# A change to a kernel

A Trainium2 kernel in Tile. Each change is traced through the code before it is run; then its result is given, and at the end why.

## The inputs

From the reference program:

~~~python
kernel_name = 'mk_gnn_ffn_d2_gnn_r16_b8f389'
~~~

The reference program's inputs, by name, type and shape:

~~~text
x: float32 [3125, 256]
src: int32 [100000]
dst: int32 [100000]
edge_weight: float32 [100000]
L0_gnn_weight: float32 [5, 256, 256]
L0_gnn_w_ih: float32 [768, 256]
L0_gnn_w_hh: float32 [768, 256]
L0_gnn_b_ih: float32 [768]
L0_gnn_b_hh: float32 [768]
L0_ffn_W1: float32 [256, 1024]
L0_ffn_b1: float32 [1024]
L0_ffn_Wg: float32 [1024, 8]
L0_ffn_bg: float32 [8]
L0_ffn_Wd: float32 [8, 1024, 256]
L0_ffn_bd: float32 [8, 256]
L1_gnn_W: float32 [8, 256, 32]
L1_gnn_a: float32 [8, 160]
L1_ffn_gate_w: float32 [256, 16]
L1_ffn_gate_b: float32 [16]
L1_ffn_w1: float32 [16, 256, 512]
L1_ffn_b1: float32 [16, 512]
L1_ffn_w2: float32 [16, 512, 256]
L1_ffn_b2: float32 [16, 256]
L1_ffn_gamma: float32 [256]
L1_ffn_beta: float32 [256]
~~~

## The kernel

This version passes the check below. Parts that the changes do not touch are left out, as marked.

~~~python
from contextlib import ExitStack
import concourse.bass as bass
import concourse.tile as tile
from concourse import mybir
from concourse._compat import with_exitstack
F32 = mybir.dt.float32
F32R = mybir.dt.float32r
BF = mybir.dt.bfloat16
I32 = mybir.dt.int32
AF = mybir.ActivationFunctionType
ALU = mybir.AluOpType
AX = mybir.AxisListType
PSUM = bass.MemoryType.PSUM
DRAM = bass.MemoryType.DRAM
SYNC = lambda: mybir.DependencyInfo(mybir.DependencyClass.Sync, mybir.DependencyReason.DATA)
P = 128
# ... lines 17 to 19 left out
NT = 25
NP = NT * P
# ... lines 22 to 24 left out
NCS = 832
NSL = NCS * P
# ... lines 27 to 33 left out
HEADS = 8
HD = D // HEADS
R = D + HEADS
BIG = 1.0e30
GEXP = 8
HID = 1024
KH = HID // P
MT0 = 32
MEXP = 16
# ... lines 43 to 46 left out
NI = 2 * NT
# ... lines 48 to 64 left out
def ln_stats(nc, pool, xt, n):
    st = pool.tile([P, n, 6], F32, name=f"ln_st{n}")
    mv = pool.tile([P, n, 2], F32, name=f"ln_mv{n}")
    rs = pool.tile([P, n], F32, name=f"ln_rs{n}")
# ... lines 69 to 75 left out
def ln_rows(nc, pool, xt, out, n):
    mv, rs = ln_stats(nc, pool, xt, n)
    for t in range(n):
        nc.vector.tensor_scalar(out[:, t], xt[:, t], mv[:, t, 0:1], rs[:, t:t + 1], op0=ALU.subtract, op1=ALU.mult)
def tables(keep,tc,dram,src_c,dst_c,w_c,src_r,tab,rec,ident,loads,first,also):
    nc=tc.nc
    st=ExitStack()
    cp=st.enter_context(tc.tile_pool(name="tc_",bufs=1))
# ... lines 84 to 92 left out
    before=cp.tile([P,P],F32,name="before")
    nc.vector.tensor_scalar(before,ti,0.0,None,op0=ALU.is_gt)
# ... lines 95 to 111 left out
    with tc.tile_pool(name="tp0",bufs=1) as tp:
# ... lines 113 to 147 left out
    wk=st.enter_context(tc.tile_pool(name="twk",bufs=2))
    pa=st.enter_context(tc.tile_pool(name="tpa",bufs=2,space=PSUM))
    ended=[]
    def adjacency():
# ... lines 152 to 158 left out
        def sums(k,same,nxt):
            b=k//8
            if k%8==0: B[b,"s"]=pa.tile([P,16,3],F32,name="sums")
            for i in range(2):
                ops=[(same[j][:,(2+i)*P:(3+i)*P],2*k+j) for j in range(i,2)]
# ... lines 164 to 215 left out
    def onehots(pool,c0,n,na,hi):
        lo=pool.tile([P,n,P],BF,name="lo")
# ... lines 218 to 229 left out
    def counts(first):
        with tc.tile_pool(name="tcn",bufs=3) as cn:
            ops=[]
            for c0 in range(0,NC,8):
                yield
                if c0%16==0: hi=cn.tile([P,16,NT],BF,name="hi")
                lo=onehots(cn,c0,8,5,None if c0%16 else hi)
                yield
                for a in ops: nc.tensor.matmul(*a[:3],start=(a[3]==0),stop=(a[3]==NC-1))
                ops=[(tot,lo[:,i],hi[:,c0%16+i],c0+i) for i in range(8)]
# ... lines 240 to 243 left out
    def bases():
        with tc.tile_pool(name="tb",bufs=1) as tb:
# ... lines 246 to 261 left out
    slot=cp.tile([P,NC],F32,name="slot")
    cnt2=cp.tile([P,NC],F32,name="cnt2")
    f=lambda t: t.rearrange("p n c -> p (n c)")
    def ranks(rk,p1,also):
        def lows(lo,c0,a,b):
            nc.vector.tensor_tensor(lo[:,a:b],niob[:,None,:].to_broadcast([P,b-a,P]),nlo[:,c0+a:c0+b,None].to_broadcast([P,b-a,P]),ALU.is_equal)
        def begin(b):
            c0=b*16
            lo=rk.tile([P,16,P],BF,name="lo"); hi=rk.tile([P,16,NT],BF,name="hi",bufs=3)
# ... lines 271 to 301 left out
        def finish(b,g,ct,hi):
            c0=b*16
# ... lines 304 to 316 left out
        for b in range(NBT):
            c0=b*16
            lo,hi=nxt.pop(0)
# ... lines 320 to 377 left out
    with tc.manual_schedule(engines={mybir.EngineType.PE,mybir.EngineType.DVE}):
        next(pairs,None)
        with gpr, tc.tile_pool(name="gprp",bufs=2,space=PSUM) as prp:
# ... lines 381 to 384 left out
        with tc.tile_pool(name="gno",bufs=2) as pre, tc.tile_pool(name="rwk",bufs=2) as rk, tc.tile_pool(name="tps",bufs=1,space=PSUM) as p1:
# ... lines 386 to 405 left out
class Gated:
    def __init__(self,tc,st,dram,x,wT,wihT,whhT,bih,bhh,ident):
        self.tc,self.st,self.ident=tc,st,ident
# ... lines 409 to 434 left out
    def norms(self,pre,psum):
        nc,hT,Hh,Hl=self.tc.nc,self.hT,self.Hh,self.Hl
        G={}
        def apply(t):
            xt,mv,rs=G[t//5]; i=t%5
# ... lines 440 to 462 left out
    def run(self,tab,order,x1,xn1):
        tc,nc,st,hT,Hh,Hl,vd,ident,x3=self.tc,self.tc.nc,self.st,self.hT,self.Hh,self.Hl,self.vd,self.ident,self.x3
# ... lines 465 to 492 left out
        def make_gates(l,c0,wd,pa):
            cs=slice(c0,c0+wd)
            S={}
# ... lines 496 to 504 left out
            def prod(o,ih,hh):
                ps=pp.tile([P,512],F32,name="pg",bufs=3)
                ops=[]
# ... lines 508 to 530 left out
            def last():
                t0=c0//P; n=(NT if c0+wd>=N else (c0+wd)//P)-t0
                sv=gx.tile([P,4,6],F32,name="sv",bufs=1); mv=gx.tile([P,4,2],F32,name="mv",bufs=1); rs=gx.tile([P,4],F32,name="rs",bufs=1)
# ... lines 534 to 547 left out
                nc.vector.tensor_scalar_add(rs[:,0:n],mv[:,0:n,1],1e-5)
                nc.scalar.activation(rs[:,0:n],rs[:,0:n],AF.Sqrt)
                nc.vector.reciprocal(rs[:,0:n],rs[:,0:n])
                for i in range(0,n,2):
                    m=min(2,n-i)
                    o=gx.tile([P,512],F32,name="d")[:,0:m*D].rearrange("p (m d) -> p m d",m=m)
                    for j in range(m):
                        nc.vector.tensor_scalar(o[:,j],xr[i//2][:,j],mv[:,i+j,0:1],rs[:,i+j:i+j+1],op0=ALU.subtract,op1=ALU.mult)
                    nc.gpsimd.dma_start(xn13[:,t0+i:t0+i+m],o)
                    yield
            def gen():
# ... lines 559 to 562 left out
                for j in range(KF):
                    r,d=S["new",j]
# ... lines 565 to 569 left out
        def advance(n=1):
            for _ in range(n):
                while live:
                    try: next(live[0]); break
                    except StopIteration: live.pop(0)
        for l in range(LAYERS):
            wv=weights(vd[l])
            for ci,(c0,wd) in enumerate(CH):
                cs=slice(c0,c0+wd)
                pa=[pp.tile([P,512],F32,name=f"pa{j}") for j in range(KF)]
                for t0,nb in BL:
# ... lines 581 to 586 left out
                    nc.scalar.copy(ah,af)
                    nc.vector.tensor_tensor(at,af,ah.bitcast(F32),ALU.subtract)
                    for i in range(nb):
                        s=t0+i
                        if l and ci==0 and s%2==0:
# ... lines 592 to 598 left out
                if ci==0:
                    while live: advance()
                    split(nc,*V,wv)
                live.append(make_gates(l,c0,wd,pa))
        while live: advance()
class Dispatch:
    def __init__(self,tc,name,pool,dram,E,SC,TC,MT,spare):
# ... lines 606 to 608 left out
        self.xid=dram.tile([NK*P*P,1],I32,name=f"xid{name}")
# ... lines 610 to 614 left out
        self.before=pool.tile([P,P],BF,name=f"be{name}")
        nc.vector.tensor_scalar(self.before,ti,0.0,None,op0=ALU.is_gt)
        self.ones=pool.tile([P,P],BF,name=f"on{name}"); nc.vector.memset(self.ones,1.0)
# ... lines 618 to 622 left out
    def add(self,fw,pp,oh,ids):
        nc,tc,E=self.tc.nc,self.tc,self.E
        n=oh.shape[1]; bc=[P,n,E]
        ob=fw.tile([P,8,E],BF,name="ob")[:,0:n]; nc.vector.tensor_copy(ob,oh)
# ... lines 627 to 629 left out
        nc.tensor.matmul(f(pr[:,1]),self.ones,f(ob),start=True,stop=True)
        at=fw.tile([P,8,E],F32,name="at")[:,0:n]
        nc.vector.tensor_tensor(at,pr[:,0],self.off[:,None,:].to_broadcast(bc),ALU.add)
# ... lines 633 to 646 left out
    def finish(self,fa,pp,pool):
# ... lines 648 to 667 left out
        nc.vector.tensor_tensor(ge,mf[:,:,None].to_broadcast(bm),inc[:,None,0:E-1].to_broadcast(bm),ALU.is_ge)
        ef=fa.tile([P,MT],F32,name="ef"); nc.vector.tensor_reduce(ef,ge,AX.X,ALU.add)
        eid=pool.tile([P,MT],I32,name=f"eid{self.name}"); nc.vector.tensor_copy(eid,ef)
        nc.vector.tensor_mul(ge,ge,nf[:,None,0:E-1].to_broadcast(bm))
        jf=fa.tile([P,MT],F32,name="jf"); nc.vector.tensor_reduce(jf,ge,AX.X,ALU.add)
        nc.vector.tensor_sub(jf,mf,jf)
        col=fa.tile([P,MT],F32,name="col")
        nc.vector.tensor_scalar(jf,jf,float(TC),None,op0=ALU.mult)
        nc.vector.scalar_tensor_tensor(col,ef,float(SC),jf,op0=ALU.mult,op1=ALU.add)
# ... lines 677 to 680 left out
        nc.vector.tensor_sub(own,own,col)
        nc.vector.tensor_mul(own,own,far)
        nc.vector.tensor_add(col,col,own)
        cc=fa.tile([P,MT,TC],F32,name="cc")
        for c in range(TC): nc.vector.tensor_scalar(cc[:,:,c],col,float(c),None,op0=ALU.add)
        ps=pp.tile([P,MT*TC],F32,name="pi_",bufs=1)
        for k in range(NK):
            o=fa.tile([P,MT*TC],F32,name="oc",bufs=2)
            nc.vector.tensor_scalar(o,cc.rearrange("p m c -> p (m c)"),pf[:,k:k+1],None,op0=ALU.is_equal)
# ... lines 690 to 693 left out
def ffn0(tc,xn,W1,b1,Wg,bg,Wd,bd,yt,pall,ident,down,dram,beside):
# ... lines 695 to 697 left out
    hd=dram.tile([NP,HID],F32,name="hd")
    xn3=xn.rearrange("(t p) d -> p t d",p=P)
    hd3=hd.rearrange("(t p) d -> p t d",p=P)
    Wdh=fp.tile([P,GEXP,KH,D],F32R,name="Wdh"); Wdl=fp.tile([P,GEXP,KH,D],F32R,name="Wdl")
    with tc.tile_pool(name="f1c",bufs=1,reuse_waits="tile") as fc:
# ... lines 703 to 705 left out
      nc.gpsimd.dma_start(bgb,bg[None,:].to_broadcast([P,GEXP]))
      nc.vector.memset(wg,0.0)
      nc.gpsimd.dma_start(wg[:,:,0:GEXP],Wg.rearrange("(k p) f -> p k f",p=P))
      with tc.tile_pool(name="f1",bufs=2,reuse_waits="tile") as fw, tc.tile_pool(name="f1p",bufs=2,space=PSUM,reuse_waits="tile") as pp:
# ... lines 710 to 713 left out
        dp=Dispatch(tc,"f0",fp,dram,GEXP,25,1,MT0,NP)
# ... lines 715 to 720 left out
        def experts():
# ... lines 722 to 727 left out
            nc.scalar.copy(bh,bt); nc.vector.tensor_copy(bdr[0:32],bh[0:32])
# ... lines 729 to 740 left out
        def rest(t0,nt,wd,HT,lg,g0):
# ... lines 742 to 745 left out
            ls=fw.tile([P,256],F32,name="ls"); nc.scalar.copy(ls[:,0:wd],pl[:,0:wd])
            yield
            for i in range(nt):
                hr=fw.tile([P,HID],F32,name="hr")
                for h in range(2):
                    ps=pp.tile([P,512],F32,name="th",bufs=2)
                    for o in range(4): nc.tensor.transpose(ps[:,o*P:(o+1)*P],HT[:,h*4+o,i*P:(i+1)*P],ident)
# ... lines 753 to 755 left out
                if i==0:
                    for q in range(nt): nc.tensor.transpose(pl[:,256+q*P:256+(q+1)*P],ls[:,q*P:(q+1)*P],ident)
                    nc.vector.tensor_reduce(lg[:,t0-g0:t0-g0+nt],pl[:,256:256+wd].rearrange("p (t j e) -> p t e j",j=4,e=32)[:,:,0:GEXP],AX.X,ALU.add)
        def picks(g0,gn,lg):
            bc=[P,gn,GEXP]
            nc.vector.tensor_add(lg,lg,bgb[:,None,:].to_broadcast(bc))
            tp=fw.tile([P,8],F32,name="top")[:,0:gn]
            nc.vector.tensor_reduce(tp,lg,AX.X,ALU.max)
            nc.vector.tensor_sub(lg,lg,tp[:,:,None].to_broadcast(bc))
            nc.scalar.activation(lg,lg,AF.Exp)
            nc.vector.tensor_reduce(tp,lg,AX.X,ALU.add)
            nc.vector.reciprocal(tp,tp)
            nc.vector.tensor_mul(lg,lg,tp[:,:,None].to_broadcast(bc))
# ... lines 769 to 774 left out
        def columns(c):
# ... lines 776 to 780 left out
            for k in range(KF):
                for i in range(nt): nc.tensor.transpose(ps[:,k,i*P:(i+1)*P],xr[:,i,k*P:(k+1)*P],ident)
# ... lines 783 to 786 left out
        for c,(t0,nt,g0,gn) in enumerate(chunks):
# ... lines 788 to 791 left out
            for o in range(KH):
# ... lines 793 to 797 left out
                nc.scalar.activation(HT[:,o,0:wd],ps,AF.Gelu,bias=b1c[:,o:o+1])
                if o: next(tail,None)
                if o in (0,3,6): next(more,None)
# ... lines 801 to 808 left out
    with tc.tile_pool(name="f2a",bufs=1,reuse_waits="tile") as fa, tc.tile_pool(name="f2ap",bufs=1,space=PSUM,reuse_waits="tile") as pp:
# ... lines 810 to 812 left out
        nc.vector.tensor_scalar(oh40,eid[0:BR],rowe,None,op0=ALU.is_equal)
        nc.vector.tensor_scalar_min(idg,ids,float(NP-1))
    ysc=[]
    with tc.tile_pool(name="f2",bufs=2,reuse_waits="tile") as fw, tc.tile_pool(name="f2p",bufs=2,space=PSUM,reuse_waits="tile") as pp:
        aside=beside()
        def rows(m):
            hr=fw.tile([P,HID],F32,name="hr",bufs=4)
            nc.gpsimd.indirect_dma_start(out=hr,out_offset=None,in_=hd[:,:],in_offset=bass.IndirectOffsetOnAxis(ap=idg[:,m:m+1],axis=0))
            Hh=fw.tile([P,KH,P],F32R,name="Hh",bufs=3); Hl=fw.tile([P,KH,P],F32R,name="Hl",bufs=3)
            ps=pp.tile([P,KH,P],F32,name="tp")
            for o in range(KH): nc.tensor.transpose(ps[:,o],hr[:,o*P:(o+1)*P],ident)
# ... lines 824 to 827 left out
        for m in range(MT0):
            Hh,Hl,v=nxt.pop(0)
            if m+1<MT0: nxt.append(rows(m+1))
            next(aside,None); next(aside,None)
            py=pp.tile([P,D],F32,name="py")
            dy=lambda t,k: t[:,bass.ds(v,1),k].rearrange("p a d -> p (a d)")
            nc.tensor.matmul(py,oh40[:,m:m+1].to_broadcast([BR,P]),bdr,start=True,stop=False)
# ... lines 835 to 841 left out
            if ysc: tc.declare_no_dep(q.ins,group="f0y",reason="each place has its own row")
# ... lines 843 to 847 left out
class Nodes:
# ... lines 849 to 852 left out
    def setup(self):
        tc,nc=self.tc,self.tc.nc
        with tc.tile_pool(name="np0",bufs=1,reuse_waits="tile") as pool:
# ... lines 856 to 859 left out
            for i in range(3):
                nc.scalar.dma_start(coef[:,i],self.a[None,:,i*HD:(i+1)*HD].to_broadcast([P,HEADS,HD]))
            nc.scalar.dma_start(self.a5h.rearrange("p (h o) -> p h o",o=HD),self.a[None,:,4*HD:5*HD].to_broadcast([P,HEADS,HD]))
# ... lines 863 to 875 left out
    def run(self,x1,yt,ysc,pall,x2,tab_d,hs_hi,hs_lo,ident):
# ... lines 877 to 879 left out
        with tc.tile_pool(name="n1",bufs=2,reuse_waits="tile") as fw, tc.tile_pool(name="n1p",bufs=3,space=PSUM,reuse_waits="tile") as pp:
            def rows(t0,n):
# ... lines 882 to 888 left out
                mv,rs=ln_stats(nc,fw,x,n)
                nb=fw.tile([P,5],F32,name="nb")
                nc.vector.scalar_tensor_tensor(nb[:,0:n],mv[:,:,0],-1.0,rs,op0=ALU.mult,op1=ALU.mult)
                xn=fw.tile([P,5,D],F32,name="xn")
                for t in range(n):
                    nc.scalar.activation(xn[:,t],x[:,t],AF.Identity,bias=nb[:,t:t+1],scale=rs[:,t:t+1])
                return xn
            G=[(0,1),(1,2),(3,3)]+[(t0,min(5,NT-t0)) for t0 in range(6,NT,5)]
            tiles=[]; X={}
            for g,(t0,n) in enumerate(G): tiles+=[(g,t0,n,t) for t in range(n)]
            def columns(g,t0,n,t):
                if t==0 and g+1<len(G): X[g+1]=rows(*G[g+1])
                ps=pp.tile([P,KF,P],F32,name="tp")
                for k in range(KF): nc.tensor.transpose(ps[:,k],X[g][:,t,k*P:(k+1)*P],ident)
# ... lines 903 to 907 left out
            for i,(g,t0,n,t) in enumerate(tiles):
                xh,xl=nxt
                if i+1<len(tiles): nxt=columns(*tiles[i+1])
                if t==0: row=fw.tile([P,5,R],F32,name="row")
# ... lines 912 to 916 left out
                h=row[:,t,0:D]; s=t0+t
                nc.scalar.copy(h,ph[:,0:D])
                nc.scalar.copy(hs_hi[:,s,0:D],h)
# ... lines 920 to 923 left out
                q=fw.tile([P,HEADS],F32,name="q")
                nc.vector.tensor_reduce(q,pc.rearrange("p (h o) -> p h o",o=HD),AX.X,ALU.add)
                nc.vector.tensor_add(row[:,t,D:R],ph[:,D:R],q)
                ns=fw.tile([P,HEADS],F32,name="ns")
                nc.vector.scalar_tensor_tensor(ns,ph[:,R:R+HEADS],-1.0,q,op0=ALU.mult,op1=ALU.subtract)
                split(nc,hs_hi[:,s,D:R],hs_lo[:,s,D:R],ns)
                if t==n-1: nc.sync.dma_start(td3[:,t0:t0+n],row[:,0:n])
NG = NCS // 2
# ... lines 932 to 937 stand in the diff
        self.tc,self.dram=tc,dram
        iota_p=cp.tile([P,1],F32,name="iota_p")
        it_i=cp.tile([P,1],I32,name="it_i")
        nc.gpsimd.iota(it_i,pattern=[[0,1]],base=0,channel_multiplier=1)
        nc.vector.tensor_copy(iota_p,it_i)
        self.niota_p=cp.tile([P,1],F32,name="niota_p"); nc.vector.tensor_scalar(self.niota_p,iota_p,-1.0,None,op0=ALU.mult)
        row_i=cp.tile([P,P],I32,name="row_i")
        nc.gpsimd.iota(row_i,pattern=[[1,P]],base=0,channel_multiplier=0)
        iota_r=cp.tile([P,P],F32,name="iota_r")
        nc.vector.tensor_copy(iota_r,row_i)
        ones=cp.tile([1,8],F32,name="ones8"); nc.vector.memset(ones,1.0)
        wa=cp.tile([P,2,2,4,32],F32,name="wa")
        self.acol=cp.tile([P,2,2],F32,name="acol"); self.hsel=cp.tile([P,4],F32,name="hsel"); self.g1_a=g1_a
        self.iota_p,self.iota_r,self.ones,self.wa=iota_p,iota_r,ones,wa
        self.c0r=cp.tile([1,NB],F32,name="c0r")
    def weights(self):
        nc,wa,iota_p,g1_a=self.tc.nc,self.wa,self.iota_p,self.g1_a
# ... lines 955 to 961 left out
        for h in range(4):
            nc.vector.tensor_scalar(hsel[:,h:h+1],iota_p,float(h*HD),None,op0=ALU.is_ge)
        for h in range(3):
            nc.vector.tensor_sub(hsel[:,h:h+1],hsel[:,h:h+1],hsel[:,h+1:h+2])
        for kind in range(2):
            for half in range(2):
                for q in range(4):
                    nc.vector.tensor_scalar(wa[:,kind,half,q,8*q+4*half:8*q+4*half+4],hsel,acol[:,kind,half:half+1],None,op0=ALU.mult)
    def setup(self,keep,rec,recw,ident):
# ... lines 971 to 977 stand in the diff
        cbl=dram.tile([NCS],F32,name="cbl")
        ohl=dram.tile([NB,2,P],F32,name="ohl")
        self.til,self.lol,self.rsl,self.esl,self.cfl,self.cbl,self.ohl=til,lol,rsl,esl,cfl,cbl,ohl
        with tc.tile_pool(name="ep",bufs=1,reuse_waits="tile") as ep, tc.tile_pool(name="epp",bufs=2,space=PSUM,reuse_waits="tile") as epp:
            rc=ep.tile([P,NCS],I32,name="rc")
            q=nc.sync.dma_start(rc,rec.rearrange("(p c) t -> p (c t)",p=P))
            for j in recw: tc.add_manual_dep(q.ins,j.name,SYNC(),reason="the edges by source")
            yield
            srf=ep.tile([P,NCS],F32,name="srf")
            self.dsti=keep.tile([P,NCS],I32,name="dsti"); self.lof=keep.tile([P,NCS],F32,name="lof")
            nc.vector.tensor_single_scalar(self.dsti,rc,(1<<SH)-1,op=ALU.bitwise_and)
            lof=self.lof
            self.sources(rc,srf,lof)
            edge=ep.tile([1,P],F32,name="edge_"); nc.vector.memset(edge,-5.0)
            nc.sync.dma_start(lin[None,0:P],edge)
            nc.sync.dma_start(lin[None,NSL+P:NSL+2*P],edge)
            for dst,srct,off in ((lin,srf,P),(lol,lof,0)):
                for b in range(0,NCS,P):
# ... lines 996 to 1002 stand in the diff
        with tc.tile_pool(name="eq",bufs=1,reuse_waits="tile") as ep:
            Q=104; S8=NCS//Q
            cur=ep.tile([Q,S8,P],F32,name="cur")
            nc.sync.dma_start(cur,lin[P:P+NSL].rearrange("(q s p) -> q s p",s=S8,p=P))
            for shift,lt,ct in ((-1,rsl,cfl),(1,esl,cbl)):
                oth=ep.tile([Q,S8,P],F32,name="oth")
                nc.sync.dma_start(oth,lin[P+shift:P+shift+NSL].rearrange("(q s p) -> q s p",s=S8,p=P))
                f=oth
                nc.vector.tensor_tensor(f,cur,oth,ALU.not_equal)
                nc.vector.tensor_scalar_mul(f,f,-BIG)
                lv=lt.rearrange("b (j q h) p -> j q b h p",j=4,q=4)
                for s8 in range(S8):
                    for hf in range(2):
                        nc.sync.dma_start(lv[s8%4,hf*2+s8//4],f[hf::2,s8,None,:].to_broadcast([NB,HEADS,P]))
                    yield
# ... lines 1018 to 1025 stand in the diff
            nc.sync.dma_start(ohl[:,:,:],oh2)
            nc.sync.dma_start(c0r,rsl[:,0,0:1].rearrange("b s -> s b"))
            nc.vector.tensor_scalar(c0r,c0r,0.0,None,op0=ALU.is_equal)
            tf=ep.tile([1,NG],F32,name="tf")
            nc.sync.dma_start(tf,lin[P:P+NSL].rearrange("(g s) -> g s",s=2*P)[:,0:1].rearrange("g s -> s g"))
            nc.vector.tensor_scalar_min(tf,tf,float(NP-1))
            tid=ep.tile([1,NG],I32,name='tid'); nc.vector.tensor_copy(tid,tf)
            nc.vector.tensor_single_scalar(tid,tid,7,op=ALU.logical_shift_right)
            nc.sync.dma_start(til[:,:],tid)
    def sources(self,rc,srf,lof):
# ... lines 1036 to 1039 left out
        nc.vector.tensor_copy(lof,rc)
        neg=rc.bitcast(F32)
        nc.vector.tensor_scalar(neg,srf,float(NP),-1000.0,op0=ALU.is_ge,op1=ALU.mult)
        nc.vector.tensor_add(lof,lof,neg)
    def run(self,rec,tab_d,hs_hi,hs_lo,acc,ident):
        tc,nc,iota_p,iota_r,ones,wa,c0r=self.tc,self.tc.nc,self.iota_p,self.iota_r,self.ones,self.wa,self.c0r
        til,lol,rsl,esl,cfl,cbl,ohl=self.til,self.lol,self.rsl,self.esl,self.cfl,self.cbl,self.ohl
        st=ExitStack()
        cp=st.enter_context(tc.tile_pool(name="ec",bufs=1,reuse_waits="tile"))
        dsti,lof=self.dsti,self.lof
        hdp=st.enter_context(tc.tile_pool(name="hdp",bufs=11,reuse_waits="tile"))
        wk=st.enter_context(tc.tile_pool(name="wk",bufs=2,reuse_waits="tile"))
# ... lines 1052 to 1056 left out
        QC=4
        nc.gpsimd.memset(acc,0.0)
        carry0=cp.tile([1,HEADS,17],F32,name="carry0"); nc.vector.memset(carry0,-BIG)
        blk={}
        perm=lambda ap: ap.rearrange("o (j q h) -> o h q j",j=4,q=4)
        hqj=lambda ap: ap.rearrange("o h (q j) -> o h q j",q=4)
        def loads(k):
            b=blk[k]={"hd":[],"lt":[],"ohT":[],"oh":[],"ab":{},"df":{},"v":{}}
            for nm,l in (("rs",rsl),("es",esl)):
                t=wk.tile([P,P],F32,name=nm,bufs=3)
                nc.sync.dma_start(t,l[k])
                b[nm]=t
            b["cf"]=wk.tile([1,HEADS,17],F32,name="cf",bufs=3)
            b["cb"]=wk.tile([1,HEADS,17],F32,name="cb",bufs=3)
            nc.vector.memset(b["cf"][:,:,0],-BIG)
            nc.vector.memset(b["cb"][:,:,16],-BIG)
            nc.sync.dma_start(b["cf"][:,:,1:17],cfl[None,None,k*BC:(k+1)*BC].to_broadcast([1,HEADS,BC]))
            nc.sync.dma_start(b["cb"][:,:,0:16],cbl[None,None,k*BC:(k+1)*BC].to_broadcast([1,HEADS,BC]))
            b["tid"]=wk.tile([1,GB],I32,name="tid_",bufs=4)
            nc.sync.dma_start(b["tid"],til[:,k*GB:(k+1)*GB])
            if k:
                b["oh1"]=wk.tile([1,2,P],F32,name="oh1",bufs=3)
                nc.sync.dma_start(b["oh1"],ohl[k-1:k])
            b["l32"]=wk.tile([P,4,4,HEADS],F32,name="l32")
        def gathers(k,s):
            b=blk[k]
            t=hdp.tile([P,QC,R],F32,name="hd")
            for c in range(QC):
# ... lines 1085 to 1099 stand in the diff
        def a_hs(k,g):
            b=blk[k]; s,gl=divmod(g,2)
            v=b["v"].pop(g)
            hp=ps_h.tile([P,2,512],F32,name="hp")
            for c in range(2):
                l=b["ohT"][s][:,(gl*2+c)*P:(gl*2+c+1)*P]
                nc.tensor.matmul(hp[:,c,0:R],l,hs_hi[:,bass.ds(v,1)].rearrange("p a r -> p (a r)"),start=True,stop=False)
                nc.tensor.matmul(hp[:,c,0:R],l,hs_lo[:,bass.ds(v,1)].rearrange("p a r -> p (a r)"),start=False,stop=True)
            df=b["df"][g]=wk.tile([P,2,R],F32,name="df",bufs=3)
            nc.vector.tensor_tensor(df,b["hd"][s][:,gl*2:gl*2+2],hp[:,:,0:R],ALU.subtract)
        def a_t(k,g):
            b=blk[k]; df=b["df"].pop(g); s,gl=divmod(g,2)
            dT=ps_t.tile([P,2,2,P],F32,name="dT")
            for c in range(2):
                for half in range(2):
                    nc.tensor.transpose(dT[:,half,c],df[:,c,half*P:(half+1)*P],ident)
            ab=b["ab"][g]=wk.tile([P,2,2,2,P],F32,name="ab",bufs=3)
            nc.scalar.activation(ab[:,0],dT,AF.Abs)
            nc.scalar.activation(ab[:,1],dT,AF.Square)
            nc.scalar.copy(b["l32"][:,gl*2:gl*2+2,s],df[:,:,D:R])
        def a_red(k,q):
            b=blk[k]
            if q==0: b["al"]=ps_a.tile([P,P],F32,name="al")
            al=b["al"]
            for kind in range(2):
                for half in range(2):
                    for j in range(4):
# ... lines 1127 to 1143 stand in the diff
                nc.tensor.matmul(al[32*j:32*j+32,:],b["l32"][:,j].rearrange("p q h -> p (q h)"),ident,start=False,stop=True,
                    tile_position=(0,32*j),skip_group_check=True)
# ... lines 1146 to 1151 stand in the diff
            nc.vector.tensor_tensor_scan(mf,b["rs"],alpha,-BIG,op0=ALU.add,op1=ALU.max)
            yield
            m=ps_m.tile([P,512],F32,name="pm")
# ... lines 1155 to 1198 stand in the diff
            if k:
                b["sc"]=wk.tile([P,HEADS],F32,name="sc")
                nc.scalar.copy(b["sc"],m[:,136:144])
            yield
        def c_start(k):
            if k:
                u=nc.vector.value_load(blk[k-1]["tid"][0:1,GB-1:GB],min_val=0,max_val=NT-1)
                a=acc[:,bass.ds(u,1),0:D].rearrange("p a (h o) -> p (a h) o",o=HD)
                nc.vector.tensor_tensor(a,a,blk[k]["sc"][:,:,None].to_broadcast([P,HEADS,HD]),ALU.mult)
# ... lines 1208 to 1233 stand in the diff
            b=blk[k]
            u=nc.vector.value_load(b["tid"][0:1,g:g+1],min_val=0,max_val=NT-1)
            a=acc[:,bass.ds(u,1)].rearrange("p a r -> p (a r)")
            nc.vector.tensor_tensor(a,a,b["ag"],ALU.add)
        LAG=2*GB
        def at(f,t,n=GB):
            if 0<=t<NB*n: f(*divmod(t,n))
        with tc.manual_schedule(engines={mybir.EngineType.PE,mybir.EngineType.DVE,mybir.EngineType.Activation}):
            part=iter(())
            for t in range(NB*GB+LAG+1):
                k,g=divmod(t,GB); q=t//2
                if t==0:
                    loads(0); loads(1)
                    for i in range(2): at(gathers,i,4)
                    rows(0,0); rows(0,1); a_id(0,0)
# ... lines 1249 to 1266 stand in the diff
                    at(c_oh,c//2+1,4); at(c_lo,c//2,4)
        st.close()
def ffn1(ctx,tc,x3,xn,y0,gw,gb,w1,b1,w2,b2,gamma,beta,out,ident,down,dram):
    nc=tc.nc
    st=ExitStack()
    fp=st.enter_context(tc.tile_pool(name="qp",bufs=1,reuse_waits="tile"))
    xnd=dram.tile([NP,D],F32,name="xnd"); xnd3=xnd.rearrange("(t p) d -> p t d",p=P)
    yt=dram.tile([2*NP+MT1*TS,D],F32,name="yt1"); yt3=yt[0:2*NP,:].rearrange("(k t p) d -> p k t d",p=P,k=2)
    gam=fp.tile([P,D],F32,name="gam"); bet=fp.tile([P,D],F32,name="bet")
    nc.scalar.dma_start(gam,gamma[None,:].to_broadcast([P,D])); nc.scalar.dma_start(bet,beta[None,:].to_broadcast([P,D]))
# ... lines 1277 to 1281 left out
    fc=st.enter_context(tc.tile_pool(name="qc",bufs=1,reuse_waits="tile"))
    with tc.tile_pool(name="qw",bufs=2,reuse_waits="tile") as fw:
        gwt=fc.tile([P,KF,32],F32,name="gwt"); nc.vector.memset(gwt,0.0); nc.scalar.dma_start(gwt[:,:,0:MEXP],gw.rearrange("(k p) f -> p k f",p=P))
        gbb=fc.tile([P,MEXP],F32,name="gbb"); nc.scalar.dma_start(gbb,gb[None,:].to_broadcast([P,MEXP]))
# ... lines 1286 to 1288 left out
        before=fc.tile([P,P],BF,name="be1"); nc.vector.tensor_scalar(before,ti,0.0,None,op0=ALU.is_gt)
        ones=fc.tile([P,P],BF,name="on1"); nc.vector.memset(ones,1.0)
# ... lines 1291 to 1298 left out
        with tc.tile_pool(name="qp1",bufs=2,space=PSUM,reuse_waits="tile") as pp:
            bc=[P,NT,MEXP]
            lg=fw.tile(bc,F32,name="lg",bufs=1)
            for runs in ([(0,4),(4,4),(8,4),(12,4)],[(16,3),(19,3),(22,3)]):
# ... lines 1303 to 1305 left out
                for t0,n in runs:
                    xT=fw.tile([P,KF,4*P],F32,name="xT",bufs=4)
                    for k in range(KF):
                        ps=pp.tile([P,4*P],F32,name="tp")
                        for i in range(n): nc.tensor.transpose(ps[:,i*P:(i+1)*P],xn[:,t0+i,k*P:(k+1)*P],ident)
                        if k: nc.vector.tensor_copy(xT[:,k,0:n*P],ps[:,0:n*P])
                        else: nc.scalar.copy(xT[:,k,0:n*P],ps[:,0:n*P])
# ... lines 1313 to 1316 left out
                ls=fw.tile([P,4*P],F32,name="ls"); nc.scalar.copy(ls[0:R,0:n0*P],pl[0:R,0:n0*P])
                for i in range(n0):
                    ps=pp.tile([P,4*P],F32,name="tp")
                    nc.tensor.transpose(ps[:,0:R],ls[0:R,i*P:(i+1)*P],ident[0:R,0:R])
                    t0=runs[0][0]+i
                    nc.vector.tensor_tensor(lg[:,t0:t0+n0*(len(runs)-1)+1:n0],ps[:,0:R].rearrange("p (j e) -> p j e",e=32)[:,:,0:MEXP],
                        gbb[:,None,:].to_broadcast([P,len(runs),MEXP]),ALU.add)
            oh1,m1=first_max(nc,fc,"fa",lg,down,NT,MEXP)
            nc.vector.scalar_tensor_tensor(lg,oh1,-BIG,lg,op0=ALU.mult,op1=ALU.add)
            oh2,m2=first_max(nc,fc,"fb",lg,down,NT,MEXP)
            ob=fw.tile([P,NI,MEXP],BF,name="ob",bufs=1)
            nc.scalar.copy(ob[:,0:NT],oh1); nc.scalar.copy(ob[:,NT:NI],oh2)
# ... lines 1329 to 1333 left out
            for h in range(2):
                nc.tensor.matmul(f(pr[h]),before,f(ob[:,h*HF:(h+1)*HF]),start=True,stop=True)
                nc.tensor.matmul(f(pr[2+h]),ones,f(ob[:,h*HF:(h+1)*HF]),start=True,stop=True)
                nc.scalar.copy(cum[:,:,1+h*HF:1+(h+1)*HF].rearrange("p e t -> p t e"),pr[2+h])
# ... lines 1338 to 1348 left out
            nc.vector.tensor_tensor(acc,acc,exc[:,:,None].to_broadcast([P,MEXP,NI+1]),ALU.add)
# ... lines 1350 to 1358 left out
            hi=fw.tile([P,NI],F32,name="hi",bufs=1); lo=fw.tile([P,NI],F32,name="lo1",bufs=1)
            nc.vector.tensor_copy(hi,hi_i); nc.vector.tensor_copy(lo,sli)
            pid=pp.tile([P,NS],F32,name="pl",bufs=1)
            for c0 in range(0,NI,10):
                ol=fw.tile([P,10,P],F32,name="ol"); orr=fw.tile([P,10,NS],F32,name="orr")
                nc.vector.tensor_tensor(ol,iof[:,None,:].to_broadcast([P,10,P]),lo[:,c0:c0+10,None].to_broadcast([P,10,P]),ALU.is_equal)
                nc.vector.tensor_tensor(orr,iof[:,None,0:NS].to_broadcast([P,10,NS]),hi[:,c0:c0+10,None].to_broadcast([P,10,NS]),ALU.is_equal)
                for i in range(10):
                    c=c0+i
                    nc.scalar.activation(orr[:,i],orr[:,i],AF.Copy,scale=pick[:,c:c+1])
                    nc.tensor.matmul(pid,ol[:,i],orr[:,i],start=(c==0),stop=(c==NI-1))
            v=fw.tile([P,NS],F32,name="v1",bufs=1); nc.vector.tensor_copy(v,pid)
            em=fw.tile([P,NS],F32,name="em",bufs=1); nc.vector.tensor_single_scalar(em,v,0.0,op=ALU.is_equal)
# ... lines 1372 to 1378 left out
            nc.vector.tensor_tensor(ge,iof[:,0:MT1,None].to_broadcast(bm),inc[:,None,0:MEXP-1].to_broadcast(bm),ALU.is_ge)
# ... lines 1380 to 1382 left out
            nc.vector.tensor_scalar(oe,ef[0:MEXP],iop[0:MEXP],None,op0=ALU.is_equal)
# ... lines 1384 to 1387 left out
    with tc.tile_pool(name="q2",bufs=2,reuse_waits="tile") as fw, tc.tile_pool(name="q2p",bufs=2,space=PSUM,reuse_waits="tile") as pp:
        def front(m):
# ... lines 1390 to 1400 left out
            for k in range(KF):
                for i in range(2): nc.tensor.transpose(ps[:,k,i*P:(i+1)*P],xs[:,i,k*P:(k+1)*P],ident)
# ... lines 1403 to 1406 left out
        nc.scalar.activation(e,e,AF.Exp)
# ... lines 1408 to 1411 left out
        nc.vector.tensor_mul(oh1,oh1,gs[:,0,:,None].to_broadcast(bc))
        nc.vector.tensor_mul(oh2,oh2,gs[:,1,:,None].to_broadcast(bc))
        nc.vector.tensor_add(gt,oh1,oh2)
        def bias(t):
            pb=pp.tile([P,512],F32,name="pb",bufs=1)
            nc.tensor.transpose(pb[0:MEXP,256:256+P],gt[:,t],ident)
            gT=fw.tile([MEXP,P],F32,name="gT"); nc.scalar.copy(gT,pb[0:MEXP,256:256+P])
# ... lines 1419 to 1421 left out
        for m in range(MT1):
            wh1,wl1,wh2,wl2,xh,xl=nxt
            Hh=fw.tile([P,KM,TS],F32R,name="Hh"); Hl=fw.tile([P,KM,TS],F32R,name="Hl")
            for o in range(KM):
# ... lines 1426 to 1431 left out
                nc.scalar.activation(hr[:,o%2],ps[:,o%2],AF.Relu,bias=b1s[:,m,o:o+1])
# ... lines 1433 to 1436 left out
            py=pp.tile([P,2,D],F32,name="py")
# ... lines 1438 to 1444 left out
            for i in range(2):
                q=nc.gpsimd.indirect_dma_start(out=yt[:,:],out_offset=bass.IndirectOffsetOnAxis(ap=idy[:,2*m+i:2*m+i+1],axis=0),in_=y[:,i],in_offset=None)
                if ysc: tc.declare_no_dep(q.ins,group="f1y",reason="each place has its own row")
                tc.add_to_no_dep_group("f1y",q.ins)
                ysc.append(q.ins)
            if m<NT:
                t=m
                bias(t)
                nc.gpsimd.tensor_tensor(x3[:,t],x3[:,t],bet,ALU.add)
    with tc.tile_pool(name="q3",bufs=2,reuse_waits="tile") as fw:
        for t0 in range(0,NT,5):
# ... lines 1456 to 1459 left out
            sta=fw.tile([P,5,6],F32,name="sta"); mv=fw.tile([P,5,2],F32,name="mv1"); rs=fw.tile([P,5],F32,name="rs1"); nb=fw.tile([P,5],F32,name="nb")
# ... lines 1461 to 1465 left out
            nc.vector.tensor_scalar_add(rs,mv[:,:,1],1e-5)
            nc.scalar.activation(rs,rs,AF.Sqrt)
            nc.vector.reciprocal(rs,rs)
            nc.vector.scalar_tensor_tensor(nb,mv[:,:,0],-1.0,rs,op0=ALU.mult,op1=ALU.mult)
            o=fw.tile([P,5,D],F32,name="o")
            for i in range(5):
                t=t0+i
                nc.scalar.activation(o[:,i],y0[:,t],AF.Identity,bias=nb[:,i:i+1],scale=rs[:,i:i+1])
# ... lines 1474 to 1488 left out
):
    nc=tc.nc
    ctx.enter_context(nc.allow_non_contiguous_dma(reason="weights by feature tile"))
    dram=ctx.enter_context(tc.tile_pool(name="dram",bufs=1,space=DRAM))
    tab=dram.tile([PAIRS+4*P,1],F32,name="tab")
    rec=dram.tile([NSL,1],I32,name="rec")
    x1=dram.tile([NP,D],F32,name="x1"); xn1=dram.tile([NP,D],F32,name="xn1"); x2=dram.tile([NP,D],F32,name="x2")
    yt0=dram.tile([NP+2*P*P,D],F32,name="yt0")
    tab_d=dram.tile([NP,R],F32,name="tab_d")
    cst=ctx.enter_context(tc.tile_pool(name="cst",bufs=1))
    ident=cst.tile([P,P],F32,name="ident"); down=cst.tile([P,MEXP],F32,name="down")
    di=cst.tile([P,P],I32,name="di")
    nc.gpsimd.iota(di,pattern=[[1,P]],base=0,channel_multiplier=-1)
    nc.vector.tensor_scalar(ident,di,0.0,None,op0=ALU.is_equal)
# ... lines 1503 to 1505 left out
    with ExitStack() as st:
# ... lines 1507 to 1509 left out
        gated=Gated(tc,gst,dram,x,g0_wT,g0_wihT,g0_whhT,g0_bih,g0_bhh,ident)
        order,recw=tables(keep,tc,dram,src_c,dst_c,w_c,src_r,tab,rec,ident,gated.loads,gated.products,gated.norms)
# ... lines 1512 to 1514 left out
    nodes=Nodes(tc,ek,g1_W,g1_a); edges=Edges(tc,ek,dram,g1_a)
    def beside():
        yield from nodes.setup()
        er=ctx.enter_context(tc.tile_pool(name="er",bufs=1,side="right",reuse_waits="tile"))
        yield from edges.setup(er,rec,recw,ident)
        edges.weights()
    ysc=ffn0(tc,xn1,f0_W1,f0_b1,f0_Wg,f0_bg,f0_Wd,f0_bd,yt0,pall,ident,down,dram,beside)
    acc=ctx.enter_context(tc.tile_pool(name="acc_",bufs=1,reuse_waits="tile")).tile([P,NT,R],F32,name="acc")
    with tc.tile_pool(name="hs_",bufs=1,reuse_waits="tile") as hp:
        hs_hi=hp.tile([P,NT,R],F32R,name="hs_hi"); hs_lo=hp.tile([P,NT,R],F32R,name="hs_lo")
        nodes.run(x1,yt0,ysc,pall,x2,tab_d,hs_hi,hs_lo,ident)
        edges.run(rec,tab_d,hs_hi,hs_lo,acc,ident)
# ... lines 1527 to 1530 left out
    with tc.tile_pool(name="x3w",bufs=2,reuse_waits="tile") as fw:
        rs=fw.tile([P,NT,HEADS],F32,name="rs3",bufs=1)
        nc.vector.tensor_scalar_add(rs,acc[:,:,D:R],1e-16)
        nc.vector.reciprocal(rs,rs)
        for t0 in range(0,NT,5):
            for t in range(t0,t0+5):
                a=acc[:,t,0:D]
                nc.vector.tensor_tensor(a.rearrange("p (h o) -> p h o",o=HD),a.rearrange("p (h o) -> p h o",o=HD),rs[:,t,:,None].to_broadcast([P,HEADS,HD]),ALU.mult)
# ... lines 1539 to 1542 left out
            for t in range(5):
                nc.scalar.activation(xn[:,t0+t],x3[:,t0+t],AF.Identity,bias=nb[:,t:t+1],scale=r[:,t:t+1])
    ffn1(ctx,tc,x3,xn,acc[:,:,0:D],f1_gw,f1_gb,f1_w1,f1_b1,f1_w2,f1_b2,f1_gamma,f1_beta,out,ident,down,dram)
_INS = [
    "x", "src", "src_row", "dst", "edge_weight",
# ... lines 1548 to 1554 left out
def kernel(**inputs):
# ... lines 1556 to 1568 left out
    a["dst"] = columns(a["dst"], NP - 1)
# ... lines 1570 to 1586 left out
~~~

## The check

Each version is built for the chip and then run in the instruction-level simulator with its race detector on. The run must end, and the outputs must be finite and agree with the reference within bounds. A version can fail by a data race, a semaphore race, a deadlock, NaN or inf, wrong values, a read of memory that it has not written, or a refusal by the build. The simulator fills memory that was never written with NaN and refuses most reads of bytes that still belong to an earlier tile. Tile gives a tile its slot at its first write; tiles of one tag take their slots in the order in which the code first writes them, while other ready work may be reordered; a deadlock over slots is found when the kernel is built. The race detector takes semaphore waits and drains, with what follows from them, as order. Queue order serves between TensorE's matmuls and transposes, except in the row-tile case below; on another engine it does not order a compute instruction's write after an earlier compute instruction's read, whatever the distance. It also counts as data races, when nothing orders them, two engines on one PSUM bank and 32-partition quadrant, reads included; two matmuls from different row tiles of one tiling mode into one bank and quadrant; and two Pool instructions in which different Q7 cores both read or both write the same 16 partitions, the cores being counted from each operand's start partition. A wait on an engine's compute instruction covers its earlier compute instructions. Most reads of SBUF or PSUM bytes last written under another tensor's name are refused, padding included.

## Change 1, to the kernel above

~~~diff
--- before.py
+++ after.py
@@ -932,6 +932,8 @@
 BC = 16
 NB = NCS // BC
 GB = BC // 2
+RD = ()
+HY = (0, 1, 2, 3)
 class Edges:
     def __init__(self,tc,pool,dram,g1_a):
         nc=tc.nc; cp=pool
@@ -971,7 +973,7 @@
         tc,nc,dram,iota_r,c0r=self.tc,self.tc.nc,self.dram,self.iota_r,self.c0r
         til=dram.tile([1,NG],I32,name="til")
         lin=dram.tile([NSL+2*P],F32,name="lin")
-        lol=dram.tile([NSL],F32,name="lol")
+        lol=dram.tile([NSL],BF,name="lol")
         rsl=dram.tile([NB,P,P],F32,name="rsl")
         esl=dram.tile([NB,P,P],F32,name="esl")
         cfl=dram.tile([NCS],F32,name="cfl")
@@ -996,7 +998,7 @@
                     n=min(P,NCS-b)
                     ps=epp.tile([P,P],F32,name="tp0")
                     nc.tensor.transpose(ps[0:n,:],srct[:,b:b+n],ident)
-                    rw=ep.tile([P,P],F32,name="rw",bufs=3)
+                    rw=ep.tile([P,P],BF if dst is lol else F32,name="rwl" if dst is lol else "rw",bufs=3)
                     nc.scalar.copy(rw[0:n,:],ps[0:n,:])
                     nc.sync.dma_start(dst[off+b*P:off+(b+n)*P].rearrange("(a b) -> a b",b=P),rw[0:n,:])
                     yield
@@ -1018,8 +1020,9 @@
                 m=ep.tile([Q,S8],F32,name="m_",bufs=2)
                 nc.vector.tensor_reduce(m,f,AX.X,ALU.min)
                 nc.sync.dma_start(ct.rearrange("(q s) -> q s",s=S8),m)
-            lastc=ep.tile([NB,1],F32,name="lastc")
-            nc.sync.dma_start(lastc,lol.rearrange("(b s) -> b s",b=NB)[:,BC*P-1:BC*P])
+            lastb=ep.tile([NB,1],BF,name="lastb"); lastc=ep.tile([NB,1],F32,name="lastc")
+            nc.sync.dma_start(lastb,lol.rearrange("(b s) -> b s",b=NB)[:,BC*P-1:BC*P])
+            nc.vector.tensor_copy(lastc,lastb)
             oh2=ep.tile([NB,2,P],F32,name="oh2")
             nc.vector.tensor_scalar(oh2[:,0],iota_r[0:NB],lastc,None,op0=ALU.is_equal)
             nc.vector.tensor_scalar(oh2[:,1],iota_r[0:NB],lastc,None,op0=ALU.not_equal)
@@ -1085,15 +1088,18 @@
                 nc.gpsimd.indirect_dma_start(out=t[:,c],out_offset=None,in_=tab_d[:,:],
                     in_offset=bass.IndirectOffsetOnAxis(ap=dsti[:,k*BC+s*QC+c:k*BC+s*QC+c+1],axis=0))
             b["hd"].append(t)
-            lt=wk.tile([P,QC*P],F32,name="loT",bufs=4)
+            lt=wk.tile([P,QC*P],BF,name="loT",bufs=4)
             nc.sync.dma_start(lt,lol[None,(k*BC+s*QC)*P:(k*BC+(s+1)*QC)*P].to_broadcast([P,QC*P]))
             b["lt"].append(lt)
         def rows(k,s):
             b=blk[k]
             o=wk.tile([P,QC*P],F32R,name="ohT",bufs=4)
             lt=b["lt"][s]
-            nc.scalar.activation(lt,lt,AF.Abs,bias=self.niota_p)
-            nc.scalar.activation(o,lt,AF.Relu,bias=1.0,scale=-1.0)
+            if s in RD:
+                nc.vector.tensor_scalar(o,lt,iota_p[:,0:1],None,op0=ALU.is_equal)
+            else:
+                nc.scalar.activation(lt,lt,AF.Abs,bias=self.niota_p)
+                nc.scalar.activation(o,lt,AF.Relu,bias=1.0,scale=-1.0)
             b["ohT"].append(o)
         def a_id(k,g):
             blk[k]["v"][g]=nc.tensor.value_load(blk[k]["tid"][0:1,g:g+1],min_val=0,max_val=NT-1)
@@ -1127,17 +1133,8 @@
                         ab=b["ab"][q*2+j//2]
                         nc.tensor.matmul(al[32*j:32*j+32,:],wa[:,kind,half,q],ab[:,kind,half,j%2],
                             start=(q==0 and kind==0 and half==0),stop=False,tile_position=(0,32*j),skip_group_check=True)
-        def spread(row):
-            r=wk.tile([1,P],F32,name="rowm")
-            nc.scalar.copy(perm(r),hqj(row))
-            return r
-        def col(m,c0,r):
-            nc.tensor.matmul(m[:,c0:c0+1],r,ones[:,0:1],start=True,stop=True)
-            t=wk.tile([P,1],F32,name="colm")
-            nc.scalar.copy(t,m[:,c0:c0+1])
-            return t
         def maxima(k):
-            b=blk[k]; al=b["al"]; m=None
+            b=blk[k]; al=b["al"]
             rv=lambda t: t.rearrange("o h c -> o (h c)")[:,::-1]
             fl=lambda t: t.rearrange("o h c -> o (h c)")
             for j in range(4):
@@ -1146,6 +1143,7 @@
             yield
             t=wk.tile([P,P],F32,name="t02")
             nc.scalar.activation(t,al,AF.Copy,scale=0.2)
+            yield
             alpha=wk.tile([P,P],F32,name="alpha")
             nc.vector.tensor_tensor(alpha,t,al,ALU.max)
             mf=wk.tile([P,P],F32,name="mf")
@@ -1155,44 +1153,51 @@
             nc.tensor.matmul(m[0:1,0:P],mf[:,P-1:P],ident,start=True,stop=True)
             yield
             d1=wk.tile([1,HEADS,17],F32,name="d1")
-            nc.vector.tensor_copy(d1[:,:,0],(blk[k-1]["S"] if k else carry0)[:,:,16])
             nc.scalar.copy(hqj(d1[:,:,1:17]),perm(m[0:1,0:P]))
+            nc.scalar.copy(d1[:,:,0],(blk[k-1]["S"] if k else carry0)[:,:,16])
+            yield
             S=b["S"]=wk.tile([1,HEADS,17],F32,name="S",bufs=3)
             nc.vector.tensor_tensor_scan(fl(S),fl(b["cf"]),fl(d1),-BIG,op0=ALU.add,op1=ALU.max)
-            r=spread(S[:,:,0:16])
-            yield
-            ci=col(m,128,r)
+            yield
+            r=wk.tile([1,P],F32,name="rowm")
+            nc.scalar.copy(perm(r),hqj(S[:,:,0:16]))
+            yield
+            nc.tensor.matmul(m[:,128:129],r,ones[:,0:1],start=True,stop=True)
             yield
             mf2=wk.tile([P,P],F32,name="mf2")
-            nc.vector.tensor_tensor_scan(mf2,b["rs"],alpha,ci,op0=ALU.add,op1=ALU.max)
+            nc.vector.tensor_tensor_scan(mf2,b["rs"],alpha,m[:,128:129],op0=ALU.add,op1=ALU.max)
             mb=wk.tile([P,P],F32,name="mb")
             nc.vector.tensor_tensor_scan(mb[:,::-1],b["es"][:,::-1],mf2[:,::-1],-BIG,op0=ALU.add,op1=ALU.max)
             yield
             nc.tensor.matmul(m[0:1,256:256+P],mb[:,0:1],ident,start=True,stop=True)
             yield
             d2=wk.tile([1,HEADS,17],F32,name="d2")
-            nc.vector.memset(d2[:,:,16],-BIG)
+            nc.gpsimd.memset(d2[:,:,16],-BIG)
             nc.scalar.copy(hqj(d2[:,:,0:16]),perm(m[0:1,256:256+P]))
+            yield
             U=wk.tile([1,HEADS,17],F32,name="U")
             nc.vector.tensor_tensor_scan(rv(U),rv(b["cb"]),rv(d2),-BIG,op0=ALU.add,op1=ALU.max)
-            r=spread(U[:,:,1:17])
             if k:
                 fr=wk.tile([1,HEADS],F32,name="fr")
                 nc.vector.tensor_sub(fr,S[:,:,0],U[:,:,0])
-                nc.scalar.activation(fr,fr,AF.Exp,scale=c0r[:,k:k+1])
-            yield
-            ci=col(m,129,r)
+            yield
+            r=wk.tile([1,P],F32,name="rowm")
+            nc.scalar.copy(perm(r),hqj(U[:,:,1:17]))
+            if k: nc.scalar.activation(fr,fr,AF.Exp,scale=c0r[:,k:k+1])
+            yield
+            nc.tensor.matmul(m[:,129:130],r,ones[:,0:1],start=True,stop=True)
             yield
             mm=wk.tile([P,P],F32,name="mm")
-            nc.vector.tensor_tensor_scan(mm[:,::-1],b["es"][:,::-1],mf2[:,::-1],ci,op0=ALU.add,op1=ALU.max)
+            nc.vector.tensor_tensor_scan(mm[:,::-1],b["es"][:,::-1],mf2[:,::-1],m[:,129:130],op0=ALU.add,op1=ALU.max)
             nc.vector.tensor_sub(mm,alpha,mm)
+            yield
             ew=wk.tile([P,P],F32,name="ew")
             nc.scalar.activation(ew,mm,AF.Exp)
             yield
-            nc.tensor.transpose(m[:,384:512],ew,ident)
             if k:
                 nc.tensor.matmul(m[:,136:144],b["oh1"][:,0],fr,start=True,stop=False)
                 nc.tensor.matmul(m[:,136:144],b["oh1"][:,1],ones,start=False,stop=True)
+            nc.tensor.transpose(m[:,384:512],ew,ident)
             yield
             for q in range(4):
                 nc.scalar.copy(b["hd"][q][:,:,D:R],m[:,384:512].rearrange("p (j q h) -> p q j h",j=4,q=4)[:,q])
@@ -1208,26 +1213,28 @@
                 a=acc[:,bass.ds(u,1),D:R].rearrange("p a h -> p (a h)")
                 nc.vector.tensor_tensor(a,a,blk[k]["sc"],ALU.mult)
         def c_oh(k,s):
-            o=[wk.tile([P,2,P],ty,name=f"ohs{i}",bufs=2) for i,ty in ((0,F32),(1,F32R))]
+            o=[wk.tile([P,2,P],ty,name=f"ohs{i}{ty}",bufs=1 if i and len(HY)==2 else 2) for i,ty in ((0,F32),(1,F32R if s in HY else F32))]
             for i in range(2):
                 c0=k*BC+s*QC+2*i
-                nc.vector.tensor_tensor(o[i],iota_r[:,None,:].to_broadcast([P,2,P]),lof[:,c0:c0+2,None].to_broadcast([P,2,P]),ALU.is_equal)
+                for c in range(2): nc.vector.tensor_scalar(o[i][:,c],iota_r,lof[:,c0+c:c0+c+1],None,op0=ALU.is_equal)
             blk[k]["oh"].append(o)
         def c_w(k,s):
             h=blk[k]["hd"][s]
             f=h[:,:,0:D].rearrange("p c (h o) -> p c h o",o=HD)
             nc.vector.tensor_tensor(f,f,h[:,:,D:R,None].to_broadcast([P,QC,HEADS,HD]),ALU.mult)
         def c_hi(k,s):
+            if s not in HY: return
             b=blk[k]
             b["hi"]=wk.tile([P,2,R],F32R,name="whi"); b["lo"]=wk.tile([P,2,R],F32R,name="wlo",bufs=1)
             nc.scalar.copy(b["hi"],b["hd"][s][:,2:4])
         def c_lo(k,s):
+            if s not in HY: return
             b=blk[k]
             nc.vector.tensor_tensor(b["lo"],b["hd"][s][:,2:4],b["hi"].bitcast(F32),ALU.subtract)
         def c_mm(k,g):
             b=blk[k]; s,gl=divmod(g,2)
             ag=b["ag"]=ps_g.tile([P,R],F32,name="ag")
-            ops=[(c,v) for c in range(2) for v in ((b["hi"][:,c],b["lo"][:,c]) if gl else (b["hd"][s][:,c],))]
+            ops=[(c,v) for c in range(2) for v in ((b["hi"][:,c],b["lo"][:,c]) if gl and s in HY else (b["hd"][s][:,c],))]
             for n,(c,v) in enumerate(ops):
                 nc.tensor.matmul(ag,b["oh"][s][gl][:,c],v,start=(n==0),stop=(n==len(ops)-1))
         def c_add(k,g):
@@ -1249,18 +1256,18 @@
                 elif g==0 and k+1<NB: loads(k+1)
                 if t%2==0: at(gathers,q+2,4)
                 c=t-LAG
+                next(part,None)
                 at(c_add,c-1)
                 if c>=0 and g==0 and c<NB*GB: c_start(c//GB)
-                if g in (2,7): next(part,None)
                 at(a_hs,t)
-                if 2<g<7: next(part,None)
+                next(part,None)
                 if c%2==0: at(c_hi,c//2,4)
                 at(a_t,t-1)
                 if t%2 and t>=3: at(a_red,q-1,4)
                 at(a_id,t+1)
                 at(c_mm,c)
                 if g==1 and 0<k<=NB: part=maxima(k-1)
-                if g>0: next(part,None)
+                next(part,None)
                 if t%2: at(rows,q+2,4)
                 if c%2: at(c_w,c//2+1,4)
                 else:
~~~

### Trace

**Step 1. Hunks in order.**
- New constants `RD = ()` and `HY = (0, 1, 2, 3)`.
- DRAM `lol` becomes BF.
- The staging tile `rw` splits into a BF tag `rwl` and an F32 tag `rw`.
- `lastb` (BF) is loaded and copied to `lastc`.
- `loT` becomes BF; `rows` gains a branch on `s in RD`.
- `spread` and `col` go, and tag `colm` with them. `maxima` gets more yields, reads its scan seeds from PSUM `m`, moves one `d1` copy to ScalarE and the `d2` memset to GpSimd, and swaps the final matmul pair with the transpose.
- `c_oh` uses `tensor_scalar` per chunk under new tags; `c_hi`, `c_lo` and `c_mm` test `HY`.
- The main loop calls `next(part,None)` three times every trip.

**Step 2. Is bf16 exact enough for `lol`?** The destination's low part is 0..127, since `til` shifts by 7. Bf16 holds integers to 256 exactly. Padding edges get -1000 added, so they lie in -1000..-873 and round to nearby multiples of 4. In `rows`, `Abs` with `bias=self.niota_p` gives |lo-p|: 0..127 for real edges (exact in BF), at least 873 for padding. `Relu` of 1-x is then exactly 1 or 0. Values hold.

**Step 3. The bf16 path's operands.** `nc.scalar.copy(rw[0:n,:],ps[0:n,:])` reads F32 PSUM and writes BF SBUF, which is legal. The DMA to `lol` is BF to BF; the load into `loT` is BF to BF; `lastb` from `lol` is BF to BF. The Trainium skill ties a cast during DMA to the GpSimd queue, and no cast occurs on these sync DMAs. The b range is 0,128,...,768, with n=64 on the last trip, so 832 rows of 128 fill all of `lol`. `lastc` is written by `tensor_copy` before both `oh2` comparisons, which take an F32 scalar. A padding value matches no iota entry before or after rounding, so both rows of `oh2` keep their meaning.

**Step 4. Space.** `rwl` adds 3×256 bytes, `lastb` a few. `loT` shrinks by 4×1024 and `colm` leaves. The total of the `ep` phase cannot be formed from the printed lines; growth is small.

**Step 5. Does `maxima` finish in time?** Count its segments by yields: 1 `al` matmuls; 2 `t02`; 3 `alpha` and `mf`; 4 matmul to m[0:1,0:P]; 5 `d1`; 6 `S`; 7 `rowm`; 8 matmul column 128; 9 `mf2`, `mb`; 10 matmul 256; 11 `d2`; 12 `U`, `fr`; 13 `rowm`, Exp; 14 matmul 129; 15 `mm`; 16 `ew`; 17 pair and transpose; 18 copies into `hd` and `sc`. So 18 calls.

For t=8k+1 the generator is made, with one call after it: segment 1. Then g=2 runs 2-4, g=3 5-7, g=4 8-10, g=5 11-13, g=6 14-16, and g=7 runs 17, 18 and the end.

The first consumer is `c_w(k-1,0)`: c=8(k-1)-1, so t=8k+7, g=7, and `at(c_w,c//2+1,4)` stands after the third call. Segment 18 is the second call of that trip. Then `c_start(k-1)` at t=8k+8 reads `sc`, already emitted. First trip k=1: made at t=9, finished at t=15, `c_w(0,0)` at t=15. Last: made at t=8·52+1=417, finished at 423, inside the 433 trips. The schedule fits with one call to spare.

**Step 6. Is `al` overwritten early?** `a_red(k-1,3)` runs at t=8k+1, before the generator is created. `a_red(k,0)` runs at t=8k+3. The last reader of the old `al`, `tensor_tensor(alpha,t,al,ALU.max)`, is segment 3 at g=2. Even one slot is enough. `m` lives from segment 4 at g=2 to segment 18 at g=7, so two blocks never overlap in it.

**Step 7. Scan seed in PSUM.** `tensor_tensor_scan(mf2,b["rs"],alpha,m[:,128:129],...)` has two SBUF tensors and a PSUM pointer scalar. The Trainium skill's PSUM page limits tensor inputs from PSUM to one and says pointer scalars do not count. All operands start at partition 0, so the different-quadrant hang does not arise.

Bank order: matmul 128 writes, the scan waits on it, and the next PE write (column 256) needs `mb`, which follows `mf2` on VectorE. The second seed is likewise followed by PE writes that need `ew`, which needs `mm`. PE and VectorE are never on the bank unordered. ScalarE's reads of m for `d1` and `d2` precede `rowm`, on which the following matmul depends.

**Step 8. Accumulation bits.** `start=True` at column 128 or 129 clears the bank's bits, but earlier columns are finished and their data stay. The pair at 136:144 is consecutive, start then accumulate, and the transpose at 384:512 now comes after it, so the pair is not broken.

**Step 9. The GpSimd memset.** `nc.gpsimd.memset(d2[:,:,16],-BIG)` writes SBUF partition 0 only, legal. ScalarE fills columns 0:16, so all 17 are written before the `U` scan, which depends on both. Reuse of the slot two blocks later waits on the earlier `U` scan.

Could Pool's queue deadlock? At t=2q the gathers take slot index q+2, with 11 buffers, so they need index q-9 free. Its last `c_mm` is at t=2(q-9)+1+16=2q-1, emitted earlier. The memset needs only an older `U`. Every wait points backward in code order, so no cycle forms.

**Step 10. `d1`, `S`, `rowm`.** Both `d1` writes are now on ScalarE and precede the scan one segment later. `blk[k-1]["S"]` has three buffers and was written a block ago; for k=0 `carry0` is memset. `rowm` has two uses per block, each read by a matmul one segment later. `fr` is written in 12, exponentiated in 13 and used in 17.

**Step 11. `c_oh` and `HY`.** The new `tensor_scalar` compares `iota_r` with an F32 [P,1] column of `lof`; the highest index is 51·16+12+2+1=831. Both halves of each tile are written. With all four s in `HY`, the types are F32 and F32R and `bufs` is 2, so tag sizes are unchanged, and `c_hi`, `c_lo` and `c_mm` act as before. `RD` is empty, so the new branch in `rows` never runs.

**Step 12. Weighing.** No fault was followed to a failure. The riskiest new access is the scan seed read from `m[:,128:129]`; the chain through `mb` into the matmul at 256 closes it. The tight yield budget closes by 18 calls against 19. What remains is unprinted space and how the builder takes the PSUM seed. The forecast is a pass.

Verdict before the run: it passes the check (chance of passing: 86 in 100).

### Result

The version passed the check.

## Why change 1 passed

A near version deadlocked:

~~~text
DeadlockException: Deadlock detected!
Tile tid__41348 (needed by I-41349, InstDMACopy from kernel.py::1079) is waiting for a slot of tag 'tid_' (without tag= or offset=, a tile's tag is its name) of pool 'wk' (bufs=4); all of that tag's slots are held by tid__40013, tid__40026, tid__40398, tid__40800.
Tile oh1_41350 (needed by I-41351, InstDMACopy from kernel.py::1082) is waiting for a slot of tag 'oh1' (without tag= or offset=, a tile's tag is its name) of pool 'wk' (bufs=3); all of that tag's slots are held by oh1_40028, oh1_40400, oh1_40802.
[cut]
~~~

From that version to this one:

~~~diff
--- before.py
+++ after.py
@@ -1214,5 +1214,5 @@
                 nc.vector.tensor_tensor(a,a,blk[k]["sc"],ALU.mult)
         def c_oh(k,s):
-            o=[wk.tile([P,2,P],ty,name=f"ohs{i}{ty}",bufs=2-i) for i,ty in ((0,F32),(1,F32R if s in HY else F32))]
+            o=[wk.tile([P,2,P],ty,name=f"ohs{i}{ty}",bufs=1 if i and len(HY)==2 else 2) for i,ty in ((0,F32),(1,F32R if s in HY else F32))]
             for i in range(2):
                 c0=k*BC+s*QC+2*i
~~~

The place is the slot count of the second one-hot tile in `c_oh`. All four `s` are in `HY`, so every `s` writes a tile under the same F32R name for `i=1`. In an even trip c=2s the loop runs `at(c_oh,c//2+1,4); at(c_lo,c//2,4)`: VectorE first writes the tile of s+1, then `b["lo"]` of s. The previous tile is last read by `c_mm` at c=2s+1 (`gl` is 1), which also needs `b["lo"]`.

With `bufs=2-i` that tag has one slot. VectorE then waits on a slot that the matmul must free, the matmul waits on `c_lo`, and `c_lo` stands behind the waiting write, because `manual_schedule` names DVE. That is a cycle.

In the passing line `len(HY)==2` is false, so `bufs` is 2: the tile of s+1 takes the slot of s-1, whose last matmul was at c=2s-1.

The cut message names only `tid_` and `oh1`, both filled in `loads`. They are likely downstream: the blocked VectorE never reaches the later reads that release `tid_`. This line alone differs, so it is the cause. The rule, one slot per live tile in write order, comes from the text under The check and the message.

The trace in hindsight. No step decided the `ohs1` slot question. Step 11 quotes "`bufs` is 2" and closes on unchanged tag sizes, without following `c_oh`, `c_lo` and `c_mm` through the slots. Step 9's "Every wait points backward in code order" was tested only for Pool's gathers and memset.

Step 2 is false at "at least 873": -873 rounds to -872 in bf16, so the smallest distance is 872; the one-hot is still 0. Its range 0..127 rests partly on left-out lines of `sources`. It also calls this the destination's low part, but `self.sources(rc,srf,lof)` fills `lof` beside `srf`, from which `til` is made, while the gather index masked out of `rc` is kept in `dsti`; by these names it is the source's.

Step 7 is false where it says that the PE writes after the second seed need `ew`: with the order swapped, the first of them for k>0 is the pair at 136:144, which needs only `oh1`, `fr` and `ones`. What keeps that pair off the scan's read of `m[:,129:130]` is Tile's own ordering of two engines on one PSUM bank of a tile, not the chain through `mm` and `ew`.

Step 5's 18 segments against 19 calls recounts correctly. The pass settles step 4's space and step 7's PSUM scan seed for the build and simulator only; a chip was not run.

To carry over. When a tile's `bufs` is changed on an engine under manual schedule, check whether its next first write stands before an instruction on that engine which the slot's last reader still needs.
